# A change to a kernel

A Trainium2 kernel in Tile for eight cores. Each change is traced through the code before it is run; then its result is given, and at the end why.

## The inputs

From the reference program:

~~~python
kernel_name = 'mk_seq_postln_d1_jaxref_r4_91b065'
~~~

The reference program's inputs, by name, type and shape, before any split over the cores:

~~~text
L0_attn_hidden_states: bfloat16 [8, 1024, 256]
L0_attn_Wq: bfloat16 [256, 256]
L0_attn_bq: bfloat16 [256]
L0_attn_Wk: bfloat16 [256, 256]
L0_attn_bk: bfloat16 [256]
L0_attn_Wv: bfloat16 [256, 256]
L0_attn_bv: bfloat16 [256]
L0_attn_Wo: bfloat16 [256, 256]
L0_attn_bo: bfloat16 [256]
L0_ffn_ln1_g: bfloat16 [256]
L0_ffn_ln1_b: bfloat16 [256]
L0_ffn_w1: bfloat16 [1024, 256]
L0_ffn_b1: bfloat16 [1024]
L0_ffn_ln2_g: bfloat16 [1024]
L0_ffn_ln2_b: bfloat16 [1024]
L0_ffn_w2: bfloat16 [256, 1024]
L0_ffn_b2: bfloat16 [256]
~~~

## The kernel

This version passes the check below.

~~~python
from contextlib import ExitStack
import concourse.bass as bass
from concourse import mybir
from concourse.libnrt import (
    PhysicalAddress,
    get_dma_mask_from_physical,
    logical_to_physical_core_id,
)
ACT = mybir.ActivationFunctionType
ALU = mybir.AluOpType
AX = mybir.AxisListType
ENG = mybir.EngineType
BF16 = mybir.dt.bfloat16
F32 = mybir.dt.float32
EPS = 1e-5
CORES = ("core_a", "core_b", "hbm")
def input_shard_spec():
    return {
        "L0_attn_hidden_states": (CORES, None, None),
        "L0_ffn_w1": (CORES, None),
        "L0_ffn_w2": (None, CORES),
        "L0_ffn_ln2_g": (CORES,),
        "L0_ffn_ln2_b": (CORES,),
    }
def kernel(tc, ins, outs):
    nc = tc.nc
    out = outs[0]
    x = ins["L0_attn_hidden_states"]
    PE, DVE, SC, GP = nc.tensor, nc.vector, nc.scalar, nc.gpsimd
    with ExitStack() as ctx:
        cst = ctx.enter_context(tc.tile_pool(name="cst", bufs=1))
        wrk = ctx.enter_context(tc.tile_pool(name="wrk", bufs=3))
        ps_mm = ctx.enter_context(tc.tile_pool(name="psmm", bufs=8, space=bass.MemoryType.PSUM))
        def T(shape, dt, name):
            return cst.tile(shape, dt, name=name)
        def mm():
            return ps_mm.tile([128, 512], F32, name="mmps", tag="mm")
        def tpt():
            return ps_mm.tile([128, 2, 512], BF16, name="tpps", tag="mm")
        po_t = mm
        CHUNKS = [(0, 1), (1, 1), (2, 1), (3, 1), (4, 1), (5, 1), (6, 1), (7, 1)]
        NCH = len(CHUNKS)
        recv = [T([128, 8, n * 256], BF16, "recv%d" % k) for k, (_, n) in enumerate(CHUNKS)]
        sc_all = T([128, 8, 2], F32, "sc_all")
        t1_all = T([128, 8, 2, 128], BF16, "t1_all")
        t2c = T([128, 8, 258], BF16, "t2c")
        DVE.memset(t2c[:, :, 256:257], 1.0 / 1024.0)
        DVE.memset(t2c[:, :, 257:258], -1.0 / 1024.0)
        p4_all = T([128, 8, 4], F32, "p4_all")
        shared = [sc_all[:], t1_all[:], t2c[:], p4_all[:]] + [r[:] for r in recv]
        ctx.enter_context(tc.manual_schedule())
        cc = ctx.enter_context(
            tc.collective(replica_groups=[list(range(8))], shared_outs=shared, sems=4 + NCH))
        sem_sc, sem_t1, sem_t2, sem_p4 = cc.sems[0:4]
        sem_o = cc.sems[4:]
        def peer(arm, r):
            base = arm.logical - arm.logical % 8
            phys = logical_to_physical_core_id(base + r, arm.node_id_4)
            return PhysicalAddress.from_phys(phys, node_id=arm.node_id_4), phys
        def push(arm, dst, src, sem, r):
            pa, phys = peer(arm, r)
            mask = get_dma_mask_from_physical(arm.pa.phys, phys)
            cc.remote_dma(dst, src, remote_sem=sem, pid=pa.pnc, routing_id=pa.rid, dma_engine_mask=mask)
            return bin(mask).count("1")
        def push_all(arm, dst, src, sem):
            near, far = [], []
            cross = 0
            for d in range(8):
                pa, phys = peer(arm, d)
                mask = get_dma_mask_from_physical(arm.pa.phys, phys)
                one = bass.Dst(dst, rid=pa.rid, pnc=pa.pnc, write_sem=sem.sem)
                if mask == 0xFFFF:
                    near.append(one)
                else:
                    far.append(one)
                    cross |= mask
            assert len(near) == 4 and len(far) == 4 and bin(cross).count("1") == 8
            cc.remote_dma_fused([
                bass.RemoteDMATransfer(dma_engine_mask=0xFFFF & ~cross, src=bass.Src(src), dsts=near),
                bass.RemoteDMATransfer(dma_engine_mask=cross, src=bass.Src(src), dsts=far),
            ])
        x_sb = T([128, 8, 256], BF16, "x_sb")
        xv = x[0, :, :].rearrange("(p t) d -> p t d", t=8)
        wn = {nm: T([128, 2, 256], BF16, nm + "_n") for nm in ("Wk", "Wv", "Wq", "Wo")}
        wsh = T([128, 512], BF16, "wsh")
        def wload(eng, nm):
            eng.dma_start(wn[nm][:], ins["L0_attn_" + nm][:, :].rearrange("(c p) d -> p c d", p=128))
        warm = T([128, 128], BF16, "warm")
        DVE.memset(warm[:], 0.0)
        bpad = T([128, 256], BF16, "bpad")
        DVE.memset(bpad[:], 0.0)
        off = {}
        vrowa = T([128, 128], BF16, "vrowa")
        DVE.memset(vrowa[:], 0.0)
        vrowb = T([128, 128], BF16, "vrowb")
        DVE.memset(vrowb[:], 0.0)
        bvrow = T([128, 256], BF16, "bvrow")
        DVE.memset(bvrow[:], 0.0)
        def rows(dst, eng, lst):
            r0 = 0
            for nm, n in lst:
                eng.dma_start(dst[r0:r0 + n, :], ins[nm][:].rearrange("(c p) -> c p", p=128))
                off[nm] = r0
                r0 += n
        wload(nc.scalar, "Wk")
        nc.sync.dma_start(x_sb[:, 0:2, :], xv[:, 0:2, :])
        nc.scalar.dma_start(wsh[:, 256:512].rearrange("p (c h) -> p c h", c=2),
                            ins["L0_ffn_w2"][:, :].rearrange("(c p) h -> p c h", p=128))
        nc.sync.dma_start(wsh[:, 0:256], ins["L0_ffn_w1"][:, :])
        nc.sync.dma_start(x_sb[:, 2:4, :], xv[:, 2:4, :])
        nc.scalar.dma_start(bpad[0:1, :], ins["L0_attn_bk"][:].unsqueeze(0))
        nc.sync.dma_start(x_sb[:, 4:6, :], xv[:, 4:6, :])
        nc.sync.dma_start(x_sb[:, 6:8, :], xv[:, 6:8, :])
        rows(vrowa, nc.sync, [("L0_attn_bq", 2)])
        bo_b = T([128, 256], BF16, "bo_b")
        nc.sync.dma_start(bo_b[:], ins["L0_attn_bo"][:].partition_broadcast(128))
        wload(nc.sync, "Wq")
        nc.sync.dma_start(bvrow[0:1, :], ins["L0_attn_bv"][:].unsqueeze(0))
        wload(nc.sync, "Wv")
        wload(nc.sync, "Wo")
        rows(vrowb, nc.sync, [("L0_ffn_ln2_g", 1), ("L0_ffn_ln2_b", 1), ("L0_ffn_b2", 2), ("L0_ffn_ln1_g", 2),
                              ("L0_ffn_ln1_b", 2), ("L0_ffn_b1", 8)])
        SC.preload_act_table_set("natural_log_exp_and_others")
        ones = T([128, 128], BF16, "ones")
        DVE.memset(ones[:], 1.0)
        ones_f = T([128, 128], F32, "ones_f")
        DVE.memset(ones_f[:], 1.0)
        eps6 = T([128, 1], F32, "eps6")
        DVE.memset(eps6[:], 1e-6)
        inv1024 = T([128, 1], BF16, "inv1024")
        DVE.memset(inv1024[:], 1.0 / 1024.0)
        ident = T([128, 128], BF16, "ident")
        GP.memset(ident[:], 0.0)
        GP.affine_select(out=ident[:], in_=ident[:], compare_op=ALU.not_equal, fill=1.0, base=0,
                         pattern=[[-1, 128]], channel_multiplier=1)
        hm8 = T([128, 8], BF16, "hm8")
        GP.memset(hm8[:], 1.0)
        GP.affine_select(out=hm8[:], in_=hm8[:], compare_op=ALU.is_ge, fill=0.0, base=0,
                         pattern=[[-16, 8]], channel_multiplier=1)
        GP.affine_select(out=hm8[:], in_=hm8[:], compare_op=ALU.is_ge, fill=0.0, base=15,
                         pattern=[[16, 8]], channel_multiplier=-1)
        dsel = T([128, 1152], BF16, "dsel")
        GP.memset(dsel[:], 0.0)
        wkT = T([128, 2, 256], BF16, "wkT")
        wvT = T([128, 2, 256], BF16, "wvT")
        wqT = T([128, 2, 256], BF16, "wqT")
        woT = T([128, 2, 256], BF16, "woT")
        xT = T([128, 2, 1024], BF16, "xT")
        k_sb = T([128, 8, 256], BF16, "k_sb")
        q_sb = T([128, 2, 1024], BF16, "q_sb")
        def w_transpose(nm, dst, ev):
            tp = tpt()
            for dc in range(2):
                for c in range(2):
                    PE.transpose(tp[:, dc, c * 128:(c + 1) * 128], wn[nm][:, c, dc * 128:(dc + 1) * 128], ident[:])
            if ev is None:
                return tp
            ev(dst[:], tp[:, :, 0:256])
        def x_transpose(pr, ev):
            tp = tpt()
            for tt in range(2):
                for dc in range(2):
                    PE.transpose(tp[:, dc, tt * 128:(tt + 1) * 128],
                                 x_sb[:, pr * 2 + tt, dc * 128:(dc + 1) * 128], ident[:])
            ev(xT[:, :, pr * 256:(pr + 1) * 256], tp[:, :, 0:256])
        kps, fr, fe = {}, {}, {}
        def k_proj(pr):
            pk = mm()
            kps[pr] = pk
            for tt in range(2):
                t = pr * 2 + tt
                sl = slice(t * 128, (t + 1) * 128)
                o = pk[:, tt * 256:(tt + 1) * 256]
                PE.matmul(o, xT[:, 0, sl], wkT[:, 0, :], start=True, stop=False)
                PE.matmul(o, xT[:, 1, sl], wkT[:, 1, :], start=False, stop=False)
                PE.matmul(o, ones[:], bpad[:], start=False, stop=True)
        def f_exp(key):
            fe[key] = wrk.tile([128, 512], BF16, name="fe")
            SC.activation(fe[key][:], fr[key][0][:], ACT.Exp, scale=fr[key][1])
        def k_relu(pr, eng=SC):
            r = wrk.tile([128, 512], F32, name="fr")
            if eng is SC:
                SC.activation(r[:], kps[pr][:], ACT.Relu, scale=-1.0)
            else:
                DVE.tensor_scalar(r[:], kps[pr][:], 0.0, None, ALU.min)
            fr[pr] = (r, -1.0 if eng is SC else 1.0)
        def k_max(pr):
            DVE.scalar_tensor_tensor(out=k_sb[:, pr * 2:pr * 2 + 2, :].rearrange("p t d -> p (t d)"), in0=kps[pr][:],
                                     scalar=1.0, in1=fe[pr][:], op0=ALU.add, op1=ALU.max)
        hps = mm()
        ksps = mm()
        def h_acc(pr):
            for tt in range(2):
                t = pr * 2 + tt
                for g in range(2):
                    PE.matmul(ksps[:, g:g + 1], k_sb[:, t, g * 128:(g + 1) * 128], ones[:, 0:1],
                              start=(t == 0 and g == 0), stop=(t == 7), skip_group_check=True)
                for c in range(2):
                    PE.matmul(hps[:, c * 256:(c + 1) * 256], x_sb[:, t, c * 128:(c + 1) * 128], k_sb[:, t, :],
                              start=(t == 0 and c == 0), stop=(t == 7), skip_group_check=True)
        qps = {}
        def q_proj(n, g):
            pq = mm()
            qps[n, g] = pq
            ns = slice(n * 512, (n + 1) * 512)
            gs = slice(g * 128, (g + 1) * 128)
            for dc in range(2):
                PE.matmul(pq[:], wqT[:, dc, gs], xT[:, dc, ns], start=(dc == 0), stop=(dc == 1))
        def q_relu(n, g, eng=SC):
            r = wrk.tile([128, 512], F32, name="fr")
            p = qps[n, g]
            if eng is SC:
                SC.activation(r[:], p[:], ACT.Relu, scale=-1.0, bias=nbq[:, g:g + 1])
            else:
                DVE.tensor_scalar(r[:], p[:], bq[:, g:g + 1], 0.0, ALU.add, ALU.min)
            fr[n, g] = (r, -1.0 if eng is SC else 1.0)
        def q_max(n, g):
            DVE.scalar_tensor_tensor(out=q_sb[:, g, n * 512:(n + 1) * 512], in0=qps[n, g][:], scalar=bq1[:, g:g + 1],
                                     in1=fe[n, g][:], op0=ALU.add, op1=ALU.max)
        absum = T([128, 2], F32, "absum")
        junk = T([128, 256], BF16, "junk")
        sc_send = T([128, 2], F32, "sc_send")
        cmat = T([128, 2, 256], BF16, "cmat")
        hm = T([128, 8, 16], BF16, "hm")
        hmf = hm[:].rearrange("p a b -> p (a b)")
        emat = T([128, 4, 16, 16], BF16, "emat")
        emv = emat[:].rearrange("p c (g b) i -> p c g (b i)", g=2)
        nhalf = T([128, 8], F32, "nhalf")
        cola = T([128, 4], F32, "cola")
        colb = T([128, 16], F32, "colb")
        nbq = T([128, 2], F32, "nbq")
        bq1 = T([128, 2], F32, "bq1")
        bq = cola[:, 0:2]
        ksb = T([128, 2], BF16, "ksb")
        krow = T([128, 256], BF16, "krow")
        DVE.memset(krow[:], 0.0)
        xb = T([128, 8, 256], BF16, "xb")
        lnb = T([128, 1], BF16, "lnb")
        def col(nm, i=0, n=1):
            return colb[:, off[nm] + i:off[nm] + i + n]
        ksum = T([128, 2], F32, "ksum")
        h_sb = T([128, 2, 256], BF16, "h_sb")
        kvm = T([128, 2, 128], BF16, "kvm")
        m_sb = T([128, 2, 256], BF16, "m_sb")
        qn = T([128, 2, 1024], BF16, "qn")
        s2 = T([128, 2], F32, "s2")
        delta = T([128, 2], F32, "delta")
        thr = T([128, 2], F32, "thr")
        nthr = T([128, 2], F32, "nthr")
        gd = T([128, 1], F32, "gd")
        thi = T([128, 512], BF16, "thi")
        tlo = T([128, 512], BF16, "tlo")
        tq = T([128, 512], BF16, "tq")
        t1s = T([128, 2, 128], BF16, "t1s")
        t2s = T([128, 256], BF16, "t2s")
        t2raw = T([128, 256], BF16, "t2raw")
        p4s = T([128, 4], F32, "p4s")
        hn = T([128, 8, 256], BF16, "hn")
        xc = T([128, 8, 256], F32, "xc")
        hT = T([128, 2, 1024], BF16, "hT")
        st = T([128, 8, 6], F32, "st")
        mv = T([128, 8, 2], F32, "mv")
        rin = T([128, 2, 8], F32, "rin")
        rr = T([128, 2, 8], F32, "rr")
        rho = T([128, 8], F32, "rho")
        s4 = T([128, 4], F32, "s4")
        ccol = T([128, 4], BF16, "ccol")
        crow = T([128, 256], F32, "crow")
        t2f = T([128, 256], BF16, "t2f")
        py = {}
        sc4 = T([128, 4, 2], F32, "sc4")
        sc2 = T([128, 2, 2], F32, "sc2")
        def scales():
            GP.tensor_tensor(out=sc4[:], in0=sc_all[:, 0:4, :], in1=sc_all[:, 4:8, :], op=ALU.add)
            GP.tensor_tensor(out=sc2[:], in0=sc4[:, 0:2, :], in1=sc4[:, 2:4, :], op=ALU.add)
            GP.tensor_tensor(out=s2[:], in0=sc2[:, 0, :], in1=sc2[:, 1, :], op=ALU.add)
            GP.tensor_scalar(thr[:], s2[:], 0.5 / 262144.0, 0.5e-5, ALU.mult, ALU.max)
            GP.tensor_scalar(nthr[:], s2[:], -0.5 / 262144.0, -0.5e-5, ALU.mult, ALU.min)
            GP.tensor_scalar(delta[:], s2[:], 1.0 / 262144.0, 1e-5, ALU.mult, ALU.max)
        def quant(i, step):
            sl = slice(i * 256, (i + 1) * 256)
            w = wsh[:, sl]
            if step == 0:
                GP.tensor_scalar(thi[:, sl], w, thr[:, i:i + 1], None, ALU.is_gt)
            elif step == 1:
                GP.tensor_scalar(tlo[:, sl], w, nthr[:, i:i + 1], None, ALU.is_lt)
            else:
                GP.tensor_tensor(out=tq[:, sl], in0=thi[:, sl], in1=tlo[:, sl], op=ALU.subtract)
        def den(n):
            dn = mm()
            k = 0
            for g in range(2):
                for c in range(4):
                    o = c * 256 + g * 128
                    PE.matmul(dn[:, 0:128], dsel[:, o:o + 128], q_sb[:, g, (n * 4 + c) * 128:(n * 4 + c + 1) * 128],
                              start=(k == 0), stop=(k == 7))
                    k += 1
            return dn
        def den_act(dn):
            ln = wrk.tile([128, 128], F32, name="lnz")
            z = wrk.tile([128, 128], BF16, name="zz")
            SC.activation(ln[:], dn[:, 0:128], ACT.Ln, bias=eps6[:])
            SC.activation(z[:], ln[:], ACT.Exp, scale=-1.0)
            return z
        def normq(n, z, pr):
            zb = mm()
            for g in range(2):
                for cc_ in range(2):
                    o = g * 256 + cc_ * 128
                    PE.matmul(zb[:, o:o + 128], emv[:, pr * 2 + cc_, g, :], z[:], start=True, stop=True)
            ns = slice(n * 512 + pr * 256, n * 512 + (pr + 1) * 256)
            DVE.tensor_tensor(out=qn[:, :, ns], in0=q_sb[:, :, ns], in1=zb[:].rearrange("p (g t) -> p g t", g=2),
                              op=ALU.mult)
        def x_bo(t):
            GP.tensor_tensor(out=xb[:, t, :], in0=x_sb[:, t, :], in1=bo_b[:], op=ALU.add)
        def y_pre(pr):
            py[pr] = mm()
            PE.matmul(py[pr][:], ident[:], xb[:, pr * 2:pr * 2 + 2, :].rearrange("p t d -> p (t d)"),
                      start=True, stop=False, skip_group_check=True)
        def y_mm(pr):
            for tt in range(2):
                sl = slice((pr * 2 + tt) * 128, (pr * 2 + tt + 1) * 128)
                o = py[pr][:, tt * 256:(tt + 1) * 256]
                for g in range(2):
                    PE.matmul(o, qn[:, g, sl], m_sb[:, g, :], start=False, stop=(g == 1), skip_group_check=True)
        def yt(t):
            return py[t // 2][:, (t % 2) * 256:(t % 2) * 256 + 256]
        def y_var(*ts):
            for t in ts:
                DVE.bn_stats(st[:, t, :], yt(t))
            for t in ts:
                DVE.bn_aggr(mv[:, t, :], st[:, t, :])
        def y_norm(t):
            DVE.tensor_scalar(hn[:, t, :], yt(t), mv[:, t, 0:1], rr[:, 1, t:t + 1], ALU.subtract, ALU.mult)
        def h_tr(n, engs, keep=0):
            for dc in range(2):
                tp = tpt()
                for i in range(4):
                    PE.transpose(tp[:, 0, i * 128:(i + 1) * 128], hn[:, n * 4 + i, dc * 128:(dc + 1) * 128], ident[:])
                    for _ in range(keep if dc == 0 and i < 3 else 0):
                        PE.matmul(keep_ps[:, 0:128], warm[:], warm[:], start=True, stop=True)
                o = hT[:, dc, n * 512:(n + 1) * 512]
                if engs[dc] is SC:
                    SC.activation(o, tp[:, 0, :], ACT.Identity,
                                  scale=col("L0_ffn_ln1_g", dc), bias=col("L0_ffn_ln1_b", dc))
                else:
                    DVE.tensor_scalar(o, tp[:, 0, :], col("L0_ffn_ln1_g", dc), col("L0_ffn_ln1_b", dc),
                                      ALU.mult, ALU.add)
        def r_pow(ts):
            n = ts.stop - ts.start
            DVE.tensor_scalar(rin[:, 1, ts], mv[:, ts, 1], 1.0 + EPS, EPS * EPS, ALU.mult, ALU.add)
            GP.tensor_tensor(out=rr[:, 1, ts], in0=rin[:, 1, ts], in1=nhalf[:, 0:n], op=ALU.pow)
            DVE.tensor_scalar(rin[:, 0, ts], mv[:, ts, 1], EPS, None, ALU.add)
        def rho_pow(ts):
            n = ts.stop - ts.start
            GP.tensor_tensor(out=rr[:, 0, ts], in0=rin[:, 0, ts], in1=nhalf[:, 0:n], op=ALU.pow)
            GP.tensor_tensor(out=rho[:, ts], in0=rin[:, 1, ts], in1=rr[:, 1, ts], op=ALU.mult)
            GP.tensor_tensor(out=rho[:, ts], in0=rho[:, ts], in1=rr[:, 0, ts], op=ALU.mult)
        def x1_mul(t):
            GP.tensor_tensor(out=xc[:, t, :], in0=hn[:, t, :], in1=rho[:, t:t + 1].to_broadcast([128, 256]), op=ALU.mult)
        def x1_add(t):
            GP.tensor_tensor(out=xc[:, t, :], in0=xc[:, t, :], in1=crow[:], op=ALU.add)
        def x1_res(t):
            DVE.scalar_tensor_tensor(out=xc[:, t, :], in0=hn[:, t, :], scalar=rho[:, t:t + 1], in1=crow[:],
                                     op0=ALU.mult, op1=ALU.add)
        def warm_up(n):
            wps = mm()
            for _ in range(n):
                PE.matmul(wps[:, 0:128], warm[:], warm[:], start=True, stop=True)
            return wps
        warm_up(22)
        w_transpose("Wk", wkT, DVE.tensor_copy)
        x_transpose(0, DVE.tensor_copy)
        for i in range(2):
            SC.activation(junk[:], wsh[:, i * 256:(i + 1) * 256], ACT.Abs, accum_out=absum[:, i:i + 1])
        x_transpose(1, DVE.tensor_copy)
        k_proj(0)
        pa = mm()
        PE.matmul(pa[:, 0:2], ones_f[:], absum[:], start=True, stop=True)
        DVE.tensor_copy(sc_send[:], pa[:, 0:2])
        GP.memset(cmat[:], -1.0 / 256.0)
        for c in range(2):
            GP.affine_select(out=cmat[:, c, :], in_=cmat[:, c, :], compare_op=ALU.not_equal,
                             fill=1.0 - 1.0 / 256.0, base=c * 128, pattern=[[-1, 256]], channel_multiplier=1)
        GP.tensor_copy(hm[:], hm8[:].unsqueeze(2).to_broadcast([128, 8, 16]))
        GP.memset(nhalf[:], -0.5)
        for arm in tc.SwitchCoreId([ENG.Pool], n=256):
            push_all(arm, sc_all[:, arm.logical % 8, :], sc_send[:], sem_sc)
        GP.tensor_copy(emat[:], ident[:].rearrange("p (c r) -> p c r", r=32)[:, :, 0:16].unsqueeze(3)
                       .to_broadcast([128, 4, 16, 16]))
        cc.wait_inc(sem_sc, 64, acquire=[sc_all[:]])
        x_transpose(2, DVE.tensor_copy)
        k_relu(0)
        k_proj(1)
        f_exp(0)
        k_relu(1)
        x_transpose(3, DVE.tensor_copy)
        k_proj(2)
        f_exp(1)
        k_max(0)
        w_transpose("Wq", wqT, DVE.tensor_copy)
        k_relu(2, DVE)
        k_proj(3)
        k_relu(3)
        f_exp(2)
        f_exp(3)
        for t in range(3):
            x_bo(t)
        tpv = tpt()
        PE.transpose(tpv[:, 0, 0:128], vrowa[:], ident[:])
        DVE.tensor_copy(cola[:], tpv[:, 0, 0:4])
        DVE.tensor_scalar(nbq[:], cola[:, 0:2], -1.0, None, ALU.mult)
        DVE.tensor_scalar(bq1[:], cola[:, 0:2], 1.0, None, ALU.add)
        k_max(1)
        q_proj(0, 0)
        q_relu(0, 0)
        q_proj(0, 1)
        f_exp((0, 0))
        h_acc(0)
        h_acc(1)
        k_max(2)
        k_max(3)
        q_relu(0, 1, DVE)
        f_exp((0, 1))
        scales()
        for k in range(3):
            quant(0, k)
        q_max(0, 0)
        h_acc(2)
        h_acc(3)
        DVE.tensor_copy(ksum[:], ksps[:, 0:2])
        DVE.tensor_copy(ksb[:], ksum[:])
        for g in range(2):
            SC.activation(
                dsel[:].rearrange("p (c r) -> p c r", r=288)[:, :, g * 136:g * 136 + 8],
                hm8[:].unsqueeze(1).to_broadcast([128, 4, 8]), ACT.Copy, scale=ksum[:, g:g + 1])
        SC.copy(h_sb[:].rearrange("p c d -> p (c d)"), hps[:])
        wv_ps = w_transpose("Wv", wvT, None)
        pkr = mm()
        for g in range(2):
            PE.matmul(pkr[0:1, g * 128:(g + 1) * 128], ksb[:, g:g + 1], ident[:], start=True, stop=True)
        wo_ps = w_transpose("Wo", woT, None)
        q_max(0, 1)
        DVE.tensor_copy(wvT[:], wv_ps[:, :, 0:256])
        SC.copy(krow[0:1, :], pkr[0:1, 0:256])
        dn0 = den(0)
        z0 = den_act(dn0)
        SC.copy(woT[:], wo_ps[:, :, 0:256])
        pkv = mm()
        for g in range(2):
            gs = slice(g * 128, (g + 1) * 128)
            for dc in range(2):
                PE.matmul(pkv[:, gs], wvT[:, dc, gs], h_sb[:, dc, gs], start=(dc == 0), stop=False)
            PE.matmul(pkv[:, gs], bvrow[:, gs], krow[:, gs], start=False, stop=True)
        for g in range(2):
            DVE.tensor_tensor(out=kvm[:, g, :], in0=pkv[:, g * 128:(g + 1) * 128], in1=hmf, op=ALU.mult)
        q_proj(1, 0)
        tp = tpt()
        for dc in range(2):
            PE.transpose(tp[:, dc, 0:128], tq[:, dc * 128:(dc + 1) * 128], ident[:])
        PE.transpose(tp[:, 0, 128:256], vrowb[:], ident[:])
        DVE.tensor_copy(t1s[:], tp[:, :, 0:128])
        DVE.tensor_copy(colb[:], tp[:, 0, 128:144])
        normq(0, z0, 0)
        y_pre(0)
        pm = mm()
        for g in range(2):
            PE.matmul(pm[:, g * 256:(g + 1) * 256], kvm[:, g, :], woT[:, g, :], start=True, stop=True)
        SC.copy(m_sb[:].rearrange("p g d -> p (g d)"), pm[:])
        q_relu(1, 0)
        x_bo(3)
        for k in range(3):
            quant(1, k)
        normq(0, z0, 1)
        for arm in tc.SwitchCoreId([ENG.Pool], n=256):
            push_all(arm, t1_all[:, arm.logical % 8, :, :], t1s[:], sem_t1)
        x_bo(4)
        x_bo(5)
        f_exp((1, 0))
        q_proj(1, 1)
        q_relu(1, 1)
        y_pre(1)
        y_mm(0)
        y_mm(1)
        DVE.tensor_tensor(out=gd[:], in0=col("L0_ffn_ln2_g"), in1=delta[:, 1:2], op=ALU.mult)
        DVE.tensor_copy(lnb[:], col("L0_ffn_ln2_b"))
        y_var(0, 1)
        r_pow(slice(0, 2))
        p2 = mm()
        for c in range(2):
            PE.matmul(p2[:, 0:256], tq[:, 256 + c * 128:256 + (c + 1) * 128], cmat[:, c, :], start=(c == 0), stop=(c == 1))
        SC.copy(t2raw[:], p2[:, 0:256])
        SC.activation(t2s[:], p2[:, 0:256], ACT.Identity, scale=gd[:])
        f_exp((1, 1))
        SC.preload_act_table_set("gelu_and_others")
        pp = mm()
        for c in range(2):
            PE.matmul(pp[:, c:c + 1], t2raw[:, c * 128:(c + 1) * 128], lnb[:], start=True, stop=True)
        for c in range(2):
            PE.matmul(pp[:, 2 + c:3 + c], t2s[:, c * 128:(c + 1) * 128], inv1024[:], start=True, stop=True)
        y_var(2, 3)
        r_pow(slice(2, 4))
        DVE.tensor_copy(p4s[:], pp[:, 0:4])
        for arm in tc.SwitchCoreId([ENG.Pool], n=256):
            push_all(arm, p4_all[:, arm.logical % 8, :], p4s[:], sem_p4)
        rho_pow(slice(0, 4))
        x_bo(6)
        x_bo(7)
        warm_up(12)
        y_pre(2)
        keep_ps = warm_up(4)
        for t in range(4):
            y_norm(t)
        h_tr(0, (SC, DVE), 3)
        for t in range(4):
            x1_mul(t)
        cc.wait_inc(sem_t1, 64, acquire=[t1_all[:]])
        cc.wait_inc(sem_p4, 64, acquire=[p4_all[:]])
        gT = T([128, 8, 1024], BF16, "gT")
        g2 = T([128, 8, 1024], BF16, "g2")
        osb = [T([128, n * 256], BF16, "osb%d" % k) for k, (_, n) in enumerate(CHUNKS)]
        nv = T([128, 8], F32, "nv")
        vv = T([128, 8], F32, "vv")
        rs = T([128, 8], F32, "rs")
        sz = T([128, 8], F32, "sz")
        rf = T([128, 8], F32, "rf")
        def ffn1(n, j):
            ns = slice(n * 512, (n + 1) * 512)
            pf = mm()
            for dc in range(2):
                PE.matmul(pf[:], t1_all[:, j, dc, :], hT[:, dc, ns], start=(dc == 0), stop=(dc == 1))
            SC.activation(gT[:, j, ns], pf[:], ACT.Gelu, scale=delta[:, 0:1], bias=col("L0_ffn_b1", j))
        def g_sq(n, j, eng):
            ns = slice(n * 512, (n + 1) * 512)
            if eng is SC:
                SC.activation(g2[:, j, ns], gT[:, j, ns], ACT.Square)
            else:
                eng.tensor_tensor(out=g2[:, j, ns], in0=gT[:, j, ns], in1=gT[:, j, ns], op=ALU.mult)
        po = {}
        def ffn2(t, js):
            if t not in po:
                po[t] = mm()
            p = po[t]
            sl = slice(t * 128, (t + 1) * 128)
            for j in js:
                PE.matmul(p[:, 0:258], gT[:, j, sl], t2c[:, j, 0:258], start=(j == 0), stop=(j == 7), skip_group_check=True)
                PE.matmul(p[:, 258:259], g2[:, j, sl], t2c[:, j, 256:257], start=False, stop=(j == 7), skip_group_check=True)
        zbuf = {}
        zt1 = {}
        for t in range(4, 8):
            zt1[t] = T([128, 257], F32, "zt1_%d" % t)
            DVE.memset(zt1[t][:, 256:257], 16.0 * EPS ** 0.5)
        def tail_nv(t, p):
            c = slice(t, t + 1)
            DVE.tensor_scalar(nv[:, c], p[:, 256:257], p[:, 257:258], p[:, 258:259], ALU.mult, ALU.add)
            DVE.tensor_scalar(vv[:, c], nv[:, c], EPS, EPS, ALU.add, ALU.max)
            GP.tensor_tensor(out=rs[:, c], in0=vv[:, c], in1=nhalf[:, 0:1], op=ALU.pow)
        def tail_z(t, p):
            c = slice(t, t + 1)
            zbuf[t] = wrk.tile([128, 256], F32, name="zt")
            DVE.scalar_tensor_tensor(out=zbuf[t][:], in0=p[:, 0:256], scalar=rs[:, c], in1=xc[:, t, :],
                                     op0=ALU.mult, op1=ALU.add)
        def tail_sq(t):
            c = slice(t, t + 1)
            jk = wrk.tile([128, 256], F32, name="jk2")
            DVE.tensor_tensor_reduce(out=jk[:], in0=zbuf[t][:], in1=zbuf[t][:], scale=1.0 / 256.0, scalar=EPS,
                                     op0=ALU.mult, op1=ALU.add, accum_out=sz[:, c])
            GP.tensor_tensor(out=rf[:, c], in0=sz[:, c], in1=nhalf[:, 0:1], op=ALU.pow)
        def tail_z2(t, p):
            c = slice(t, t + 1)
            DVE.scalar_tensor_tensor(out=zt1[t][:, 0:256], in0=p[:, 0:256], scalar=rs[:, c], in1=xc[:, t, :],
                                     op0=ALU.mult, op1=ALU.add)
            jk = wrk.tile([128, 257], F32, name="jk3")
            SC.activation(jk[:], zt1[t][:], ACT.Square, scale=0.0625, accum_out=sz[:, c])
            GP.tensor_tensor(out=rf[:, c], in0=sz[:, c], in1=nhalf[:, 0:1], op=ALU.pow)
        def tail_c2(t):
            SC.activation(osb[t][:], zt1[t][:, 0:256], ACT.Copy, scale=rf[:, t:t + 1])
            ship(t)
        def tail_c(t):
            c = slice(t, t + 1)
            k = [i for i, (a, n) in enumerate(CHUNKS) if a <= t < a + n][0]
            o = (t - CHUNKS[k][0]) * 256
            DVE.tensor_scalar(osb[k][:, o:o + 256], zbuf[t][:], rf[:, c], None, ALU.mult)
        ov = out[:, :, :].rearrange("r (p t) d -> p r t d", t=8)
        def ship(k):
            t0, n = CHUNKS[k]
            ts = slice(t0, t0 + n)
            for arm in tc.SwitchCoreId([ENG.Pool, ENG.SP], n=256):
                r = arm.logical % 8
                if r:
                    push(arm, recv[k][:, r, :], osb[k][:], sem_o[k], 0)
                else:
                    cc.wait_entry_barrier(synchronizes=[recv[k][:]])
                    nc.sync.dma_start(ov[:, 0, ts, :], osb[k][:].rearrange("p (t d) -> p t d", t=n))
                    total = sum(bin(get_dma_mask_from_physical(peer(arm, s)[1], arm.pa.phys)).count("1")
                                for s in range(1, 8))
                    cc.wait_inc(sem_o[k], total, acquire=[recv[k][:]])
                    nc.sync.dma_start(ov[:, 1:8, ts, :], recv[k][:, 1:8, :].rearrange("p r (t d) -> p r t d", t=n))
        def gather_t2():
            DVE.tensor_reduce(out=s4[:], in_=p4_all[:].rearrange("p r f -> p f r"), op=ALU.add, axis=AX.X)
            DVE.scalar_tensor_tensor(out=ccol[:, 0:2], in0=s4[:, 0:2], scalar=delta[:, 1:2],
                                     in1=col("L0_ffn_b2", 0, 2), op0=ALU.mult, op1=ALU.add)
            DVE.tensor_copy(ccol[:, 2:4], s4[:, 2:4])
            pb = mm()
            for qi in range(2):
                for c in range(2):
                    PE.matmul(pb[:, qi * 256:(qi + 1) * 256],
                              ccol[:, qi * 2 + c:qi * 2 + c + 1].to_broadcast([128, 128]), cmat[:, c, :],
                              start=(c == 0), stop=(c == 1))
            return pb
        def send_t2(pb):
            DVE.tensor_tensor(out=t2f[:], in0=t2s[:], in1=pb[:, 256:512], op=ALU.subtract)
            SC.copy(crow[:], pb[:, 0:256])
            for arm in tc.SwitchCoreId([ENG.Pool], n=256):
                push_all(arm, t2c[:, arm.logical % 8, 0:256], t2f[:], sem_t2)
            cc.wait_inc(sem_t2, 64, acquire=[t2c[:]])
        ffn1(0, 0)
        pb = gather_t2()
        q_max(1, 0)
        ffn1(0, 1)
        send_t2(pb)
        q_max(1, 1)
        ffn1(0, 2)
        ffn1(0, 3)
        g_sq(0, 0, SC)
        dn1 = den(1)
        zr = T([128, 128], F32, "zr")
        z1 = T([128, 128], BF16, "z1")
        DVE.tensor_scalar(zr[:], dn1[:, 0:128], 1e-6, None, ALU.add)
        DVE.reciprocal(out=zr[:], in_=zr[:])
        DVE.tensor_copy(z1[:], zr[:])
        for t in range(4):
            x1_add(t)
        ffn1(0, 4)
        g_sq(0, 1, SC)
        ffn1(0, 5)
        ffn1(0, 6)
        normq(1, z1, 0)
        normq(1, z1, 1)
        g_sq(0, 2, GP)
        g_sq(0, 3, GP)
        y_pre(3)
        ffn1(0, 7)
        y_mm(2)
        y_var(4, 5)
        r_pow(slice(4, 6))
        y_mm(3)
        g_sq(0, 4, SC)
        y_var(6, 7)
        r_pow(slice(6, 8))
        y_norm(4)
        y_norm(5)
        rho_pow(slice(4, 8))
        y_norm(6)
        y_norm(7)
        def tail(t):
            if t < 8:
                tail_nv(t, po[t])
            if 0 <= t - 1 < 8:
                tail_z(t - 1, po[t - 1])
                tail_sq(t - 1)
            if 0 <= t - 2 < 8:
                tail_c(t - 2)
                for k, (t0, n) in enumerate(CHUNKS):
                    if t0 + n - 1 == t - 2:
                        ship(k)
        g_sq(0, 5, SC)
        g_sq(0, 6, SC)
        g_sq(0, 7, SC)
        for j in range(4):
            for t in range(4):
                ffn2(t, [j])
        ffn2(0, range(4, 8))
        ffn2(1, range(4, 8))
        h_tr(1, (SC, DVE))
        tail_nv(0, po[0])
        ffn2(2, range(4, 8))
        tail_nv(1, po[1])
        tail_z(0, po[0])
        tail_sq(0)
        ffn1(1, 0)
        ffn2(3, [4, 5])
        ffn1(1, 1)
        g_sq(1, 0, SC)
        x1_res(4)
        tail_nv(2, po[2])
        tail_z(1, po[1])
        tail_c(0)
        ship(0)
        tail_sq(1)
        ffn2(3, [6, 7])
        ffn1(1, 2)
        g_sq(1, 1, DVE)
        tail_nv(3, po[3])
        tail_z(2, po[2])
        tail_c(1)
        ship(1)
        tail_sq(2)
        ffn2(4, [0])
        ffn2(5, [0])
        ffn1(1, 3)
        g_sq(1, 2, SC)
        x1_res(5)
        tail_z(3, po[3])
        tail_c(2)
        ship(2)
        tail_sq(3)
        ffn2(4, [1])
        ffn2(5, [1])
        ffn1(1, 4)
        g_sq(1, 3, DVE)
        tail_c(3)
        ship(3)
        x1_res(6)
        x1_res(7)
        ffn2(4, [2])
        ffn2(5, [2])
        ffn1(1, 5)
        g_sq(1, 4, SC)
        ffn2(4, [3])
        ffn2(5, [3])
        ffn1(1, 6)
        g_sq(1, 5, DVE)
        ffn2(4, [4])
        ffn2(5, [4])
        ffn1(1, 7)
        g_sq(1, 6, DVE)
        g_sq(1, 7, DVE)
        ffn2(4, range(5, 8))
        tail_nv(4, po[4])
        ffn2(5, range(5, 8))
        tail_nv(5, po[5])
        tail_z2(4, po[4])
        ffn2(6, range(8))
        tail_z2(5, po[5])
        tail_c2(4)
        tail_nv(6, po[6])
        tail_c2(5)
        ffn2(7, range(8))
        tail_z2(6, po[6])
        tail_nv(7, po[7])
        tail_c2(6)
        tail_z2(7, po[7])
        tail_c2(7)
~~~

## The check

Each version is built for the chip and then run in the instruction-level simulator with its race detector on. The run must end, and the outputs must be finite and agree with the reference within bounds. A version can fail by a data race, a semaphore race, a deadlock, NaN or inf, wrong values, a read of memory that it has not written, or a refusal by the build. The simulator fills memory that was never written with NaN and refuses most reads of bytes that still belong to an earlier tile. Tile gives a tile its slot at its first write; tiles of one tag take their slots in the order in which the code first writes them, while other ready work may be reordered; a deadlock over slots is found when the kernel is built.

## Change 1, to the kernel above

~~~diff
--- before.py
+++ after.py
@@ -425,6 +425,7 @@
         scales()
         for k in range(3):
             quant(0, k)
+        x_bo(3)
         q_max(0, 0)
         h_acc(2)
         h_acc(3)
@@ -462,13 +463,13 @@
         DVE.tensor_copy(t1s[:], tp[:, :, 0:128])
         DVE.tensor_copy(colb[:], tp[:, 0, 128:144])
         normq(0, z0, 0)
-        y_pre(0)
         pm = mm()
         for g in range(2):
             PE.matmul(pm[:, g * 256:(g + 1) * 256], kvm[:, g, :], woT[:, g, :], start=True, stop=True)
+        y_pre(0)
+        y_pre(1)
         SC.copy(m_sb[:].rearrange("p g d -> p (g d)"), pm[:])
         q_relu(1, 0)
-        x_bo(3)
         for k in range(3):
             quant(1, k)
         normq(0, z0, 1)
@@ -477,15 +478,14 @@
         x_bo(4)
         x_bo(5)
         f_exp((1, 0))
-        q_proj(1, 1)
-        q_relu(1, 1)
-        y_pre(1)
         y_mm(0)
         y_mm(1)
         DVE.tensor_tensor(out=gd[:], in0=col("L0_ffn_ln2_g"), in1=delta[:, 1:2], op=ALU.mult)
         DVE.tensor_copy(lnb[:], col("L0_ffn_ln2_b"))
         y_var(0, 1)
         r_pow(slice(0, 2))
+        q_proj(1, 1)
+        q_relu(1, 1)
         p2 = mm()
         for c in range(2):
             PE.matmul(p2[:, 0:256], tq[:, 256 + c * 128:256 + (c + 1) * 128], cmat[:, c, :], start=(c == 0), stop=(c == 1))
@@ -545,6 +545,18 @@
             for j in js:
                 PE.matmul(p[:, 0:258], gT[:, j, sl], t2c[:, j, 0:258], start=(j == 0), stop=(j == 7), skip_group_check=True)
                 PE.matmul(p[:, 258:259], g2[:, j, sl], t2c[:, j, 256:257], start=False, stop=(j == 7), skip_group_check=True)
+        def ffn2m(ts, js):
+            for j in js:
+                for t in ts:
+                    if t not in po:
+                        po[t] = mm()
+                    PE.matmul(po[t][:, 0:258], gT[:, j, t * 128:(t + 1) * 128], t2c[:, j, 0:258],
+                              start=(j == 0), stop=(j == 7), skip_group_check=True)
+        def ffn2s(ts, js):
+            for j in js:
+                for t in ts:
+                    PE.matmul(po[t][:, 258:259], g2[:, j, t * 128:(t + 1) * 128], t2c[:, j, 256:257],
+                              start=False, stop=(j == 7), skip_group_check=True)
         zbuf = {}
         zt1 = {}
         for t in range(4, 8):
@@ -574,7 +586,7 @@
             SC.activation(jk[:], zt1[t][:], ACT.Square, scale=0.0625, accum_out=sz[:, c])
             GP.tensor_tensor(out=rf[:, c], in0=sz[:, c], in1=nhalf[:, 0:1], op=ALU.pow)
         def tail_c2(t):
-            SC.activation(osb[t][:], zt1[t][:, 0:256], ACT.Copy, scale=rf[:, t:t + 1])
+            DVE.tensor_scalar(osb[t][:], zt1[t][:, 0:256], rf[:, t:t + 1], None, ALU.mult)
             ship(t)
         def tail_c(t):
             c = slice(t, t + 1)
@@ -673,16 +685,17 @@
         ffn2(0, range(4, 8))
         ffn2(1, range(4, 8))
         h_tr(1, (SC, DVE))
+        x1_res(4)
+        x1_res(5)
         tail_nv(0, po[0])
+        tail_nv(1, po[1])
         ffn2(2, range(4, 8))
-        tail_nv(1, po[1])
+        ffn1(1, 0)
         tail_z(0, po[0])
         tail_sq(0)
-        ffn1(1, 0)
         ffn2(3, [4, 5])
         ffn1(1, 1)
         g_sq(1, 0, SC)
-        x1_res(4)
         tail_nv(2, po[2])
         tail_z(1, po[1])
         tail_c(0)
@@ -696,48 +709,51 @@
         tail_c(1)
         ship(1)
         tail_sq(2)
-        ffn2(4, [0])
-        ffn2(5, [0])
+        ffn2m((4, 5), [0])
+        ffn2s((4, 5), [0])
         ffn1(1, 3)
         g_sq(1, 2, SC)
-        x1_res(5)
         tail_z(3, po[3])
         tail_c(2)
         ship(2)
         tail_sq(3)
-        ffn2(4, [1])
-        ffn2(5, [1])
+        ffn2m((4, 5), [1, 2])
         ffn1(1, 4)
-        g_sq(1, 3, DVE)
+        g_sq(1, 3, SC)
+        ffn2s((4, 5), [1])
+        ffn2m((4, 5), [3])
+        ffn1(1, 5)
+        g_sq(1, 4, DVE)
         tail_c(3)
         ship(3)
+        g_sq(1, 5, DVE)
+        ffn2s((4, 5), [2, 3])
+        ffn2m((4, 5), [4])
+        ffn1(1, 6)
         x1_res(6)
+        g_sq(1, 6, SC)
+        ffn2m((4, 5), [5])
+        ffn1(1, 7)
         x1_res(7)
-        ffn2(4, [2])
-        ffn2(5, [2])
-        ffn1(1, 5)
-        g_sq(1, 4, SC)
-        ffn2(4, [3])
-        ffn2(5, [3])
-        ffn1(1, 6)
-        g_sq(1, 5, DVE)
-        ffn2(4, [4])
-        ffn2(5, [4])
-        ffn1(1, 7)
-        g_sq(1, 6, DVE)
         g_sq(1, 7, DVE)
-        ffn2(4, range(5, 8))
+        ffn2s((4, 5), [4, 5])
+        ffn2m((6,), [0, 1, 2])
+        ffn2m((4,), [6, 7])
+        ffn2s((4,), [6, 7])
         tail_nv(4, po[4])
-        ffn2(5, range(5, 8))
+        ffn2m((5,), [6, 7])
+        ffn2s((5,), [6, 7])
         tail_nv(5, po[5])
         tail_z2(4, po[4])
-        ffn2(6, range(8))
+        ffn2m((6,), range(3, 8))
+        ffn2s((6,), range(8))
         tail_z2(5, po[5])
+        tail_nv(6, po[6])
         tail_c2(4)
-        tail_nv(6, po[6])
         tail_c2(5)
-        ffn2(7, range(8))
         tail_z2(6, po[6])
+        ffn2m((7,), range(8))
+        ffn2s((7,), range(8))
         tail_nv(7, po[7])
         tail_c2(6)
         tail_z2(7, po[7])
~~~

### Trace

1. Hunks in order.
 - (a) `x_bo(3)` moves up on GP; it writes `xb[:,3,:]`.
 - (b) `pm` now precedes `y_pre(0)`, and `y_pre(1)` follows at once (PSUM tag "mm", 8 slots).
 - (c) `q_proj(1,1)`/`q_relu(1,1)` move after `r_pow(slice(0, 2))` (tags "mm" and "fr").
 - (d) New helpers `ffn2m` (columns 0:258) and `ffn2s` (column 258).
 - (e) `tail_c2` moves from SC to DVE; it writes `osb[t]`.
 - (f) `x1_res(4)`, `x1_res(5)` and `tail_nv(1)` come earlier; `ffn1(1,0)` precedes `tail_z(0)`.
 - (g) The second half is reordered: ffn2 split, the engines of `g_sq(1,3)`, `(1,4)` and `(1,6)` changed, and `tail_nv(6)` and `tail_z2(6)` moved.

2. (a) Who writes `xb` before each read? `y_pre(1)` reads `xb[:, 2:4, :]`. `x_bo(2)` sits in `for t in range(3): x_bo(t)`, and `x_bo(3)` now follows `quant(0,k)`, both ahead of `y_pre(1)`. Inputs `x_sb` and `bo_b` were loaded at the top. On GP, everything ahead of `x_bo(3)` needs only `cc.wait_inc(sem_sc, 64, ...)`, which is fed by pushes of `sc_send`, made from `pa` early on PE. No later PE instruction feeds it, so PE waiting in `y_pre(1)` closes no cycle.

3. (b) PSUM slots. First-write order is now `pkv`, `q10`, `tp`, `zb0`, `pm`, `py0`, `py1`, `zb1`. At `py1` the possible holders are `pkv` (released by DVE `kvm`), `q10`, `tp` (released by the copies to `t1s` and `colb`), `zb0` (DVE `normq`), `pm` (SC copy), `py0`, and `py1` itself: 7 counting `pkv`. `zb1` would be the eighth. Only `q10`, `py0` and `py1` stay held for long; the others are freed by DVE or SC instructions whose inputs are all earlier PE work. No release among those others depends on a later PE instruction.

4. (b) Accumulation. `y_pre` writes 512 columns with `start=True`; `y_mm` adds with `start=False`. Could another group clear those bits in between? `py0` and `py1` are separate one-bank tiles, and `zb1` and `pm` are others. The Trainium skill's PSUM page says a `first_mm` clears only the output's own bank on its quadrants, so the sums survive.

5. (b) Does placing `pm` first invert a dependency? `pm` reads `kvm` (DVE, written earlier) and `woT` (SC copy, earlier). On DVE, `normq(0, z0, 0)` comes before; it waits for `zb`, which PE issues before `pm`. `SC.copy(m_sb...)` still follows `pm`, and `y_mm` reads `m_sb` afterwards. Order holds.

6. (c) `q11` is first written after `y_mm(1)`. Held then: `q10`, `py0`, `py1`, plus `q11`. `p2` and `pp` make 6; later `warm_up(12)`, `y_pre(2)` and `keep_ps` reach at most 9 by name, but `p2` is freed by two SC reads and `pp` by DVE `p4s`, all on earlier work, which leaves 7. The SC chain is `q_relu(1,1)`, the copies of `p2`, `f_exp((1,1))`, then `preload_act_table_set("gelu_and_others")`: the Exp stays before the switch.

7. (c) Tag "fr" with 3 slots: the (1,1) tile takes the slot of (0,0), released by `f_exp((0,0))` far earlier on SC. Tag "fe": (1,1) reuses the slot of (0,0), whose last reader is `q_max(0,0)`, also earlier. `q_max(1,1)` still finds both `qps[1,1]` and `fe[1,1]`.

8. (d) Does column 258 start correctly? Before, `ffn2` interleaved main and square matmuls per j. Now for t=6: `ffn2m` j=0 has `start=True` on 0:258, which clears the whole bank, so column 258's bit is clear. `ffn2s` j=0 with `start=False` overwrites; j=1..7 add. For t=4 and 5, the loop writes each tile's own bank; `ffn2s` [0] follows `ffn2m` [0]. No second `start=True` reaches the bank. A `stop=True` at j=7 before the square matmuls of t=6 does nothing on hardware, and the calls carry `skip_group_check=True`.

9. (g) Coverage. t=4 and t=5 main: [0], [1,2], [3], [4], [5], [6,7]: eight. Squares: [0], [1], [2,3], [4,5], [6,7]: eight. t=6 main: [0,1,2], then `range(3, 8)`; squares `range(8)`. t=7: all of both. No j is doubled or lost.

10. (g) Producers before readers.
 - gT: [1,2] follow `ffn1(1,2)`; [3] follows `ffn1(1,3)`; [4] follows `ffn1(1,4)`; [5] follows `ffn1(1,5)`; [6,7] follow `ffn1(1,7)`.
 - g2: `ffn2s` [0] follows `g_sq(1,0,SC)`; [1] follows `g_sq(1,1,DVE)`; [2,3] follow `g_sq(1,2,SC)` and `g_sq(1,3,SC)`; [4,5] follow the two DVE calls; [6,7] follow `g_sq(1,6,SC)` and `g_sq(1,7,DVE)`.
 - All eight squares of n=1 are present once, so no unwritten slice is read.

11. (f) `x1_res(4)` and `x1_res(5)` need `hn` (from `y_norm(4)`, `y_norm(5)`), `rho` (from `rho_pow(slice(4, 8))`) and `crow` (from `send_t2`), all earlier. `xc[:,4]` and `xc[:,5]` have no other writer. `x1_res(6)` and `x1_res(7)` still precede their `tail_z2`. `tail_nv(1)` follows the finished `ffn2(1, range(4, 8))`. At `ffn1(1,0)` the slots held are `po0`..`po3` plus draining transposes, so `pf` fits. Tag "zt": `tail_z(3)` needs the slot of `zbuf[0]`, and `tail_c(0)` comes first.

12. New operands: `zt1[t][:, 0:256]` F32 in SBUF, `rf[:, t:t+1]` F32 [128,1], output `osb[t]` BF16 [128,256], second scalar None. This is the form of `tail_c`, legal on DVE. `rf` comes from GP after SC's Square; DVE waits for it, and neither SC nor GP there needs a later DVE instruction for that t. `ship(t)` reads `osb[t]` after the DVE write, a dependency Tile records.

13. Tail order: `tail_nv(6)` reads 256:259 after `ffn2s((6,), range(8))`. `tail_z2(6)` follows it and reads `rs[6]`. `ship` order is still 0..7 on every core; each chunk has its own `sem_o[k]`, with its wait total unchanged. Cores 1..7 wait on nothing from core 0 in `ship` that comes after its waits there, so the waits of core 0 end.

14. Weighing: every moved read has an earlier writer, slots never exceed 8 in a cyclic way, and arithmetic is the same apart from the engine of the last scaling. The riskiest new access is the square column of t=6 after the main `stop=True`; `start=(j == 0)` on the same bank and `start=False` on the square matmuls close it. The forecast is a pass.

Verdict before the run: it passes the check (chance of passing: 92 in 100).

### Result

The version passed the check.

## Why change 1 passed

A near version read memory that it had not written, or went out of bounds:

~~~text
concourse.bass_interp.WorkerFailure: Worker process crashed during simulation: 1 (exit code 1), 2 (exit code 1), 3 (exit code 1), 4 (exit code 1), 5 (exit code 1), 6 (exit code 1), 7 (exit code 1), 8 (exit code 1)
Worker 1 raised RuntimeError: Attempt to read data for sbuf tensor xb_202 (id: 57) accessed memory that's partially uninitialized
(The other workers' errors are in this exception's `raised`, and on stderr.)
~~~

From that version to this one:

~~~diff
--- before.py
+++ after.py
@@ -426,4 +426,5 @@
         for k in range(3):
             quant(0, k)
+        x_bo(3)
         q_max(0, 0)
         h_acc(2)
@@ -470,5 +471,4 @@
         SC.copy(m_sb[:].rearrange("p g d -> p (g d)"), pm[:])
         q_relu(1, 0)
-        x_bo(3)
         for k in range(3):
             quant(1, k)
~~~

The easiest place to break is the hoisted `y_pre(1)`. Its matmul reads `xb[:, pr * 2:pr * 2 + 2, :]`, which is tiles 2 and 3 for pr = 1. `for t in range(3): x_bo(t)` writes only tiles 0, 1 and 2, so tile 3 needs `x_bo(3)` before the read. Here that call stands right after the `quant(0, k)` loop, well ahead of `y_pre(1)`. The read therefore has an earlier writer to wait for, although GP writes and PE reads.

The near version kept `x_bo(3)` after `q_relu(1, 0)`, below the hoisted `y_pre(1)`. A dependency is traced from accesses already in the code, so that write could only be ordered after the read. The message says `xb_202` was "partially uninitialized", which fits tile 2 written and tile 3 not. It does not name the reader, but `y_pre(1)` is the only reader of `xb[:, 3, :]`, and the two differing lines move only this writer.

In the starting kernel the old order protected this: `x_bo(3)` stood before `y_pre(1)`. The deciding rule, that a read needs its writer earlier in the code, comes from the code order, and the message confirms it.

The other regroupings hold: each of t = 4 to 7 gets eight main and eight square matmuls, and each main j = 0 clears its own bank first.

The trace in hindsight. Step 2 decided it: it named `x_bo(3)` as the writer that `y_pre(1)` needs, the fault of the near version. One phrase there is false: "everything ahead of `x_bo(3)` needs only `cc.wait_inc(sem_sc, 64, ...)`". That call only declares a count and holds no engine; reads of `sc_all` in `scales()` wait for it. GP's `quant(0, k)` also needs the load of `wsh`. The conclusion stands, since none of these needs a later PE instruction.

Step 14 named the t = 6 square column as the riskiest access; the near run points to `xb` instead. Its phrase "arithmetic is the same apart from the engine of the last scaling" is false: the squares `g_sq(1, 3)`, `g_sq(1, 4)` and `g_sq(1, 6)` change engine too, as step 1 itself lists; the pass shows the values stayed within bounds. Step 13's "wait on nothing from core 0" rests on unprinted collective internals. The pass settles the slot doubts of steps 3 and 6 in the build and simulator; a chip was not run.

To carry over. When a read that spans several slices is hoisted, list the writer of every slice and check that each call stands above the new read, including a writer on another engine left further down.
